# Splitting the first context and weight loads by contraction chunk, and the opening key projection that consumes them

A Trainium2 kernel in raw Bass, reviewed for correctness before it was run.

## The reference

~~~python
import numpy as np
import jax
import jax.numpy as jnp
def _softmax(x, axis=-1):
    return jax.nn.softmax(x, axis=axis)
def _gelu(x):
    return jax.nn.gelu(x, approximate=True)
def _silu(x):
    return jax.nn.silu(x)
def _sigmoid(x):
    return jax.nn.sigmoid(x)
def _layernorm(x, axis=-1, eps=1e-05):
    m = jnp.mean(x, axis=axis, keepdims=True)
    v = jnp.var(x, axis=axis, keepdims=True)
    return (x - m) / jnp.sqrt(v + eps)
def _scatter_add(tgt, idx, src, axis=0):
    return tgt.at[idx].add(src)
def _segment_sum(src, seg, n):
    return jax.ops.segment_sum(src, seg, n)
kernel_name = 'mk_flamingo_gated_d2_seqx_r4_4bfe82'
def setup_inputs(seed: int=0):
    np.random.seed(seed)
    _w = jnp.asarray
    def _rec_inputs():
        import jax
        import jax.numpy as jnp
        _rk = jax.random.key(seed)
        x = -0.0003929 + 0.9999 * jax.random.normal(jax.random.fold_in(_rk, 1), (4, 1024, 256), jnp.float32)
        _lenS = 1024 - jax.random.randint(jax.random.fold_in(_rk, 7), (4,), 0, max(1, 1024 // 4) + 1, jnp.int32)
        _lenS2 = 77 - jax.random.randint(jax.random.fold_in(_rk, 8), (4,), 0, max(1, 77 // 4) + 1, jnp.int32)
        _ctx_1024P = jax.random.normal(jax.random.fold_in(_rk, 11), (4, 16, 256), jnp.float32)
        _ctx_1024c = jax.random.dirichlet(jax.random.fold_in(_rk, 511), 0.3 * jnp.ones((16,), jnp.float32), (4, 77))
        _ctx_1024t = jnp.einsum('bsk,bkd->bsd', _ctx_1024c, _ctx_1024P)
        _ctx_1024t = _ctx_1024t * jax.lax.rsqrt(jnp.mean(jnp.square(_ctx_1024t)) + 1e-12) * 0.953939
        ctx_1024 = 4.13588e-05 + 0.999923 * (_ctx_1024t + 0.3 * jax.random.normal(jax.random.fold_in(_rk, 611), (4, 77, 256), jnp.float32))
        _validS = jnp.arange(1024)[None, :] < _lenS[:, None]
        _validS2 = jnp.arange(77)[None, :] < _lenS2[:, None]
        _causal = jnp.tril(jnp.ones((1024, 1024), dtype=bool))
        mask_BxS2_bf0 = jnp.logical_not(jnp.ones((4, 77), dtype=bool))
        _g = jax.random.normal(jax.random.fold_in(_rk, 9001), (2, 2), jnp.float32)
        _g = jnp.sign(_g) * jnp.maximum(jnp.abs(_g), 1.0) + (_g == 0) * 1.0
        g_xattn = _g[0]
        g_ffn = _g[1]
        return (x, ctx_1024, mask_BxS2_bf0, g_xattn, g_ffn)
    x, ctx_1024, mask_BxS2_bf0, g_xattn, g_ffn = _rec_inputs()
    def _L0_xattn_setup():
        import jax, jax.numpy as jnp
        import numpy as np
        H = 256
        B = 8
        L_CHAR = 512
        L_SUB = 256
        def _linear(x, W, b):
            return jnp.einsum('blh,oh->blo', x, W) + b
        def _interp_linear(x, out_len):
            L_in = x.shape[1]
            pos = (jnp.arange(out_len, dtype=x.dtype) + 0.5) * (L_in / out_len) - 0.5
            pos = jnp.clip(pos, 0.0, L_in - 1)
            lo = jnp.floor(pos).astype(jnp.int32)
            hi = jnp.minimum(lo + 1, L_in - 1)
            w = (pos - lo.astype(x.dtype))[None, :, None]
            return x[:, lo] * (1 - w) + x[:, hi] * w
        key = jax.random.key(seed)
        ks = jax.random.split(key, 18)
        s = 0.02
        inp = {'char_emb': jax.random.normal(ks[0], (B, L_CHAR, H), jnp.float32), 'subword_emb': jax.random.normal(ks[1], (B, L_SUB, H), jnp.float32)}
        names = ['Wq_c', 'Wk_s', 'Wv_s', 'Wq_s', 'Wk_c', 'Wv_c']
        for i, n in enumerate(names):
            inp[n] = jax.random.normal(ks[2 + 2 * i], (H, H), jnp.float32) * s
            inp['b' + n[1:]] = jax.random.normal(ks[3 + 2 * i], (H,), jnp.float32) * s
        inp['Wg'] = jax.random.normal(ks[14], (H, 2 * H), jnp.float32) * s
        inp['bg'] = jax.random.normal(ks[15], (H,), jnp.float32) * s
        return inp
    _L0_xattn_all = _L0_xattn_setup()
    _L0_xattn_in = {k: v for k, v in _L0_xattn_all.items() if k in ('Wq_c', 'bq_c', 'Wk_s', 'bk_s', 'Wv_s', 'bv_s', 'Wq_s', 'bq_s', 'Wk_c', 'bk_c', 'Wv_c', 'bv_c', 'Wg', 'bg')}
    del _L0_xattn_all
    def _L0_ffn_setup():
        import jax, jax.numpy as jnp
        import numpy as np
        B, S, D, H, DOUT, E, K = (4, 512, 256, 256, 256, 8, 2)
        key = jax.random.key(seed)
        k1, k2, k3, k4 = jax.random.split(key, 4)
        x = jax.random.normal(k1, (B, S, D), dtype=jnp.float32)
        Wr = jax.random.normal(k2, (D, E), dtype=jnp.float32) * 0.02
        Wi = jax.random.normal(k3, (E, D, H), dtype=jnp.float32) * 0.02
        Wo = jax.random.normal(k4, (E, H, DOUT), dtype=jnp.float32) * 0.02
        return {'x': x, 'Wr': Wr, 'Wi': Wi, 'Wo': Wo}
    _L0_ffn_all = _L0_ffn_setup()
    _L0_ffn_in = {k: v for k, v in _L0_ffn_all.items() if k in ('Wr', 'Wi', 'Wo')}
    del _L0_ffn_all
    def _L1_xattn_setup():
        import jax, jax.numpy as jnp
        import numpy as np
        B, LX, LY, D = (32, 256, 128, 256)
        key = jax.random.key(seed)
        k1, k2, k3, k4 = jax.random.split(key, 4)
        x = jax.random.normal(k1, (B, LX, D), dtype=jnp.float32)
        y = jax.random.normal(k2, (B, LY, D), dtype=jnp.float32)
        y_mask = jnp.zeros((B, LY), dtype=bool)
        W = jax.random.normal(k3, (D, D), dtype=jnp.float32) * (1.0 / np.sqrt(D))
        b = jax.random.normal(k4, (D,), dtype=jnp.float32) * 0.01
        return {'x': x, 'y': y, 'y_mask': y_mask, 'W': W, 'b': b}
    _L1_xattn_all = _L1_xattn_setup()
    _L1_xattn_in = {k: v for k, v in _L1_xattn_all.items() if k in ('W', 'b')}
    del _L1_xattn_all
    def _L1_ffn_setup():
        import jax, jax.numpy as jnp
        import numpy as np
        D_IN, D_HID = (256, 1024)
        def _ternary(key, shape):
            return jax.random.randint(key, shape, -1, 2).astype(jnp.float32)
        def _tlin(x, w, s):
            return jnp.einsum('bsi,oi->bso', x, w) * s
        key = jax.random.key(seed)
        ks = jax.random.split(key, 12)
        inv = lambda fan: 1.0 / np.sqrt(fan).astype(np.float32)
        return {'x': jax.random.normal(ks[0], (4, 512, D_IN), dtype=jnp.float32), 'w1_w': _ternary(ks[1], (D_HID, D_IN)), 'w1_s': jax.random.uniform(ks[2], (D_HID,), dtype=jnp.float32) * inv(D_IN), 'w2_w': _ternary(ks[3], (D_HID, D_IN)), 'w2_s': jax.random.uniform(ks[4], (D_HID,), dtype=jnp.float32) * inv(D_IN), 'h1_w': _ternary(ks[5], (D_HID, D_HID)), 'h1_s': jax.random.uniform(ks[6], (D_HID,), dtype=jnp.float32) * inv(D_HID), 'h2_w': _ternary(ks[7], (D_HID, D_HID)), 'h2_s': jax.random.uniform(ks[8], (D_HID,), dtype=jnp.float32) * inv(D_HID), 'w3_w': _ternary(ks[9], (D_IN, D_HID)), 'w3_s': jax.random.uniform(ks[10], (D_IN,), dtype=jnp.float32) * inv(D_HID)}
    _L1_ffn_all = _L1_ffn_setup()
    _L1_ffn_in = {k: v for k, v in _L1_ffn_all.items() if k in ('w1_w', 'w1_s', 'w2_w', 'w2_s', 'h1_w', 'h1_s', 'h2_w', 'h2_s', 'w3_w', 'w3_s')}
    del _L1_ffn_all
    return {'x': x, 'ctx_1024': ctx_1024, 'mask_BxS2_bf0': mask_BxS2_bf0, 'g_xattn': g_xattn, 'g_ffn': g_ffn, 'L0_xattn_Wq_c': _L0_xattn_in['Wq_c'], 'L0_xattn_bq_c': _L0_xattn_in['bq_c'], 'L0_xattn_Wk_s': _L0_xattn_in['Wk_s'], 'L0_xattn_bk_s': _L0_xattn_in['bk_s'], 'L0_xattn_Wv_s': _L0_xattn_in['Wv_s'], 'L0_xattn_bv_s': _L0_xattn_in['bv_s'], 'L0_xattn_Wq_s': _L0_xattn_in['Wq_s'], 'L0_xattn_bq_s': _L0_xattn_in['bq_s'], 'L0_xattn_Wk_c': _L0_xattn_in['Wk_c'], 'L0_xattn_bk_c': _L0_xattn_in['bk_c'], 'L0_xattn_Wv_c': _L0_xattn_in['Wv_c'], 'L0_xattn_bv_c': _L0_xattn_in['bv_c'], 'L0_xattn_Wg': _L0_xattn_in['Wg'], 'L0_xattn_bg': _L0_xattn_in['bg'], 'L0_ffn_Wr': _L0_ffn_in['Wr'], 'L0_ffn_Wi': _L0_ffn_in['Wi'], 'L0_ffn_Wo': _L0_ffn_in['Wo'], 'L1_xattn_W': _L1_xattn_in['W'], 'L1_xattn_b': _L1_xattn_in['b'], 'L1_ffn_w1_w': _L1_ffn_in['w1_w'], 'L1_ffn_w1_s': _L1_ffn_in['w1_s'], 'L1_ffn_w2_w': _L1_ffn_in['w2_w'], 'L1_ffn_w2_s': _L1_ffn_in['w2_s'], 'L1_ffn_h1_w': _L1_ffn_in['h1_w'], 'L1_ffn_h1_s': _L1_ffn_in['h1_s'], 'L1_ffn_h2_w': _L1_ffn_in['h2_w'], 'L1_ffn_h2_s': _L1_ffn_in['h2_s'], 'L1_ffn_w3_w': _L1_ffn_in['w3_w'], 'L1_ffn_w3_s': _L1_ffn_in['w3_s']}
def reference(x, ctx_1024, mask_BxS2_bf0, g_xattn, g_ffn, L0_xattn_Wq_c, L0_xattn_bq_c, L0_xattn_Wk_s, L0_xattn_bk_s, L0_xattn_Wv_s, L0_xattn_bv_s, L0_xattn_Wq_s, L0_xattn_bq_s, L0_xattn_Wk_c, L0_xattn_bk_c, L0_xattn_Wv_c, L0_xattn_bv_c, L0_xattn_Wg, L0_xattn_bg, L0_ffn_Wr, L0_ffn_Wi, L0_ffn_Wo, L1_xattn_W, L1_xattn_b, L1_ffn_w1_w, L1_ffn_w1_s, L1_ffn_w2_w, L1_ffn_w2_s, L1_ffn_h1_w, L1_ffn_h1_s, L1_ffn_h2_w, L1_ffn_h2_s, L1_ffn_w3_w, L1_ffn_w3_s):
    import jax
    import jax.numpy as jnp
    def _L0_xattn_ref(char_emb, subword_emb, Wq_c, bq_c, Wk_s, bk_s, Wv_s, bv_s, Wq_s, bq_s, Wk_c, bk_c, Wv_c, bv_c, Wg, bg):
        import jax, jax.numpy as jnp
        import numpy as np
        H = 256
        B = 8
        L_CHAR = 512
        L_SUB = 256
        def _linear(x, W, b):
            return jnp.einsum('blh,oh->blo', x, W) + b
        def _interp_linear(x, out_len):
            L_in = x.shape[1]
            pos = (jnp.arange(out_len, dtype=x.dtype) + 0.5) * (L_in / out_len) - 0.5
            pos = jnp.clip(pos, 0.0, L_in - 1)
            lo = jnp.floor(pos).astype(jnp.int32)
            hi = jnp.minimum(lo + 1, L_in - 1)
            w = (pos - lo.astype(x.dtype))[None, :, None]
            return x[:, lo] * (1 - w) + x[:, hi] * w
        h = char_emb.shape[-1]
        scale = 1.0 / jnp.sqrt(jnp.asarray(h, char_emb.dtype))
        Q_char = _linear(char_emb, Wq_c, bq_c)
        K_sub = _linear(subword_emb, Wk_s, bk_s)
        V_sub = _linear(subword_emb, Wv_s, bv_s)
        scores = jnp.einsum('bqh,bkh->bqk', Q_char, K_sub) * scale
        char2sub = jnp.einsum('bqk,bkh->bqh', jax.nn.softmax(scores, axis=-1), V_sub)
        Q_sub = _linear(subword_emb, Wq_s, bq_s)
        K_char = _linear(char_emb, Wk_c, bk_c)
        V_char = _linear(char_emb, Wv_c, bv_c)
        scores2 = jnp.einsum('bqh,bkh->bqk', Q_sub, K_char) * scale
        sub2char = jnp.einsum('bqk,bkh->bqh', jax.nn.softmax(scores2, axis=-1), V_char)
        L_char = char_emb.shape[1]
        if sub2char.shape[1] != L_char:
            sub2char = _interp_linear(sub2char, L_char)
        gate_in = jnp.concatenate([char2sub, sub2char], axis=-1)
        gate = jax.nn.sigmoid(jnp.einsum('blh,oh->blo', gate_in, Wg) + bg)
        return gate * char2sub + (1 - gate) * sub2char
    def _L0_ffn_ref(x, Wr, Wi, Wo):
        import jax, jax.numpy as jnp
        import numpy as np
        B, S, D, H, DOUT, E, K = (4, 512, 256, 256, 256, 8, 2)
        b, s, d = x.shape
        e_cnt, _, h = Wi.shape
        dout = Wo.shape[2]
        xf = x.reshape(-1, d)
        T = xf.shape[0]
        probs = jax.nn.softmax(xf @ Wr, axis=-1)
        topk_p, topk_i = jax.lax.top_k(probs, K)
        mask = topk_i[:, :, None] == jnp.arange(e_cnt)[None, None, :]
        hmix = jnp.zeros((T, K, h), dtype=xf.dtype)
        for e in range(e_cnt):
            he = xf @ Wi[e]
            hmix = hmix + jnp.where(mask[:, :, e][:, :, None], he[:, None, :], 0.0)
        o = jnp.zeros((T, K, dout), dtype=xf.dtype)
        for e in range(e_cnt):
            oe = jnp.einsum('tkh,hd->tkd', hmix, Wo[e])
            o = o + jnp.where(mask[:, :, e][:, :, None], oe, 0.0)
        out = jnp.sum(o * topk_p[:, :, None], axis=1)
        return out.reshape(b, s, dout)
    def _L1_xattn_ref(x, y, y_mask, W, b):
        import jax, jax.numpy as jnp
        import numpy as np
        B, LX, LY, D = (32, 256, 128, 256)
        x_proj = jax.nn.relu(jnp.einsum('bxd,ed->bxe', x, W) + b)
        y_proj = jax.nn.relu(jnp.einsum('byd,ed->bye', y, W) + b)
        scores = jnp.einsum('bxd,byd->bxy', x_proj, y_proj)
        scores = jnp.where(y_mask[:, None, :], -jnp.inf, scores)
        att = jax.nn.softmax(scores, axis=-1)
        return jnp.einsum('bxy,byd->bxd', att, y)
    def _L1_ffn_ref(x, w1_w, w1_s, w2_w, w2_s, h1_w, h1_s, h2_w, h2_s, w3_w, w3_s):
        import jax, jax.numpy as jnp
        import numpy as np
        D_IN, D_HID = (256, 1024)
        def _ternary(key, shape):
            return jax.random.randint(key, shape, -1, 2).astype(jnp.float32)
        def _tlin(x, w, s):
            return jnp.einsum('bsi,oi->bso', x, w) * s
        h = jax.nn.silu(_tlin(x, w1_w, w1_s)) * _tlin(x, w2_w, w2_s)
        h = jax.nn.gelu(_tlin(h, h1_w, h1_s), approximate=False)
        h = jax.nn.gelu(_tlin(h, h2_w, h2_s), approximate=False)
        return _tlin(h, w3_w, w3_s)
    x = x + jnp.tanh(g_xattn[0]) * _L0_xattn_ref(_layernorm(x, axis=-1), ctx_1024, L0_xattn_Wq_c, L0_xattn_bq_c, L0_xattn_Wk_s, L0_xattn_bk_s, L0_xattn_Wv_s, L0_xattn_bv_s, L0_xattn_Wq_s, L0_xattn_bq_s, L0_xattn_Wk_c, L0_xattn_bk_c, L0_xattn_Wv_c, L0_xattn_bv_c, L0_xattn_Wg, L0_xattn_bg)
    x = x + jnp.tanh(g_ffn[0]) * _L0_ffn_ref(_layernorm(x, axis=-1), L0_ffn_Wr, L0_ffn_Wi, L0_ffn_Wo)
    x = x + jnp.tanh(g_xattn[1]) * _L1_xattn_ref(_layernorm(x, axis=-1), ctx_1024, mask_BxS2_bf0, L1_xattn_W, L1_xattn_b)
    x = x + jnp.tanh(g_ffn[1]) * _L1_ffn_ref(_layernorm(x, axis=-1), L1_ffn_w1_w, L1_ffn_w1_s, L1_ffn_w2_w, L1_ffn_w2_s, L1_ffn_h1_w, L1_ffn_h1_s, L1_ffn_h2_w, L1_ffn_h2_s, L1_ffn_w3_w, L1_ffn_w3_s)
    return x
_drawn_inputs = setup_inputs
def setup_inputs(seed=0):
    import zlib
    import numpy as np
    out = dict(_drawn_inputs(seed))
    spreads = {'g_ffn': (-1.0, 0.2)}
    factors = {}
    for name, (base, spread) in spreads.items():
        noise = np.random.default_rng([zlib.crc32(name.encode()), seed]).standard_normal(out[name].shape)
        drawn = base * np.exp(spread * noise) if base else spread * noise
        out[name] = jnp.asarray(drawn.astype(out[name].dtype))
    for name, factor in factors.items():
        out[name] = (out[name] * factor).astype(out[name].dtype)
    return out
~~~

## The kernel before

This version passed the check below.

Parts that the change does not touch are left out, as marked.

~~~python
from contextlib import ExitStack
import numpy as np
import concourse.bass as bass
from concourse import mybir
F32 = mybir.dt.float32
F32R = mybir.dt.float32r
BF16 = mybir.dt.bfloat16
I32 = mybir.dt.int32
U8 = mybir.dt.uint8
U16 = mybir.dt.uint16
ALU = mybir.AluOpType
ACT = mybir.ActivationFunctionType
X = mybir.AxisListType.X
P = 128
B, S, D, L = 4, 1024, 256, 77
KC = D // P
JT = S // P
NT = B * JT
G = 4
NG = NT // G
GN = G * P
E = 8
HID = 1024
HC = HID // P
BL = B * L
NW = (2 * KC + 2 * HC) * HID + HC * D
PIECE = 1024
RING = 5
ND = 2
SORTS = [(1, 1), (2, 2)]
NS = len(SORTS)
NJ = [n * JT for b, n in SORTS]
TJ = [(b - 1) * JT for b, n in SORTS]
EB = [2 * n + E - 1 for n in NJ]
JM, EM = max(NJ), max(EB)
CHUNK = 4
NCK = [-(-n // CHUNK) for n in EB]
PAIRS = [-(-n // 2) for n in EB]
# ... lines 39 to 44 left out
SLICE = PIECE
NCHECK = NW // SLICE
EPS = 1e-5
FAR = -3.0e38
TAKEN = 3.0e38
SCALE = float(D) ** -0.5
COLS = ["bk_s", "bq_s", "bv_s", "bv_c", "bq_c", "bk_c", "b1"]
ROWS = ["bv_s", "bg", "bv_c"]
AW = ["Wk_sT", "Wq_sT", "Wq_c", "Wk_c", "Wv_sT", "WgT0", "Wv_cT", "WgT1", "Wv_c"]
XUPD_A = NT
STATS_A = 2 * B
UP_A = 0
def program(nc, d):
    ctx = ExitStack()
    with ctx:
# ... lines 60 to 71 left out
        def sem(name):
            return ctx.enter_context(nc.semaphore(name))
# ... lines 74 to 84 left out
        gh = place("small", "gate_half", [P, 1])
        cols = place("small", "bias_columns", [P, len(COLS), KC])
        sc1 = place("small", "mlp_scales", [P, 4, HC])
        sc3 = place("small", "mlp_out_scale", [P, D])
# ... lines 89 to 104 left out
        KT = place("weights", "keys_T", [P, KC, BL], at=cursor["weights"] - B * 2 * D * 4)
        QT = place("weights", "queries_T", [P, KC, BL])
        VVh = place("weights", "values_and_gate_high", [L, B, 2 * D], F32R,
                    at=cursor["weights"] - 2 * KC * BL * 4 + B * 2 * D * 4)
        IT = place("weights", "interpolation_T", [L, S], F32R)
        IT_f = place("weights", "interpolation_T_loaded", [L, S], at=cursor["weights"] - S * 4)
# ... lines 111 to 202 left out
        wk = room["work"][0]
        rows = place("work", "bias_rows", [L, len(ROWS), D])
        aw_at = cursor["work"]
        aw = place("work", "attention_weights", [P, len(AW), KC, D])
        dead_at = cursor["work"]
        ctxT = place("work", "context_T", [P, KC, BL])
        E1 = place("work", "probs", [P, JT, L], at=cursor["work"] - KC * BL * 4)
        ctxr = place("work", "context", [L, B, D])
        VT = place("work", "values_T", [P, KC, BL])
        P2T = place("work", "probs_back_T", [P, JT, L], at=cursor["work"] - KC * BL * 4)
        A12 = place("work", "score_maps_both", [P, KC, B, 2, L])
        maskT = place("work", "mask_T", [L, B], U8)
# ... lines 215 to 222 left out
        cursor["work"] += 2 * D * 4
        c12h = place("work", "score_biases_high", [2, 2, BL], F32R, at=cursor["work"] - 4 * D * 4)
        onef = place("work", "ones", [2, P])
        cursor["work"] += 4 * D * 4 - 2 * 1248 + 32 - P * 4
# ... lines 227 to 237 left out
        kept = cursor["work"]
        c12f = place("work", "score_biases", [2, 2, BL], at=kept - GN * 4)
        cursor["work"] = kept
        lg = place("work", "logits", [P, G, 2 * E])
# ... lines 242 to 280 left out
        PT = place("work", "probs_c_T", [L, GN], at=ud_at)
        EC = place("work", "probs_c", [P, G, L])
        w1t_at = cursor["work"]
        w1t = place("work", "context_weight", [P, KC, D])
        w1h = place("work", "context_weight_high", [P, KC, D], F32R, at=w1t_at)
        ypT = place("work", "context_projected_T", [P, KC, BL])
        mcol = place("work", "mask_bias", [L, B])
        ps = ctx.enter_context(nc.psum_tensor("psum", [P, 8, 512], F32))
        ctx_in = sem("context_T_loaded")
        aw0_in = sem("first_weight_loaded")
        cols_in = sem("bias_columns_loaded")
        small_in = sem("small_inputs_loaded")
        aw1_in = sem("second_weight_loaded")
        aw2_in = sem("map_weights_loaded")
        aw3_in = sem("other_weights_loaded")
        it_in = sem("interpolation_loaded")
        it_r = sem("interpolation_ready")
# ... lines 298 to 304 left out
        pstep = sem("pool_step_done")
        proj = sem("projection_in_psum")
        proj_v = sem("projection_saved_by_vector")
        proj_s = sem("projection_saved_by_scalar")
# ... lines 309 to 424 left out
        def row(name):
            return rows[:, ROWS.index(name), :]
        def wa(name):
            return aw[:, AW.index(name)]
        def of(t, i, *rest):
            return t[:, bass.ds(i, 1)].rearrange("p o c -> p (o c)")
        class Steps:
# ... lines 432 to 441 left out
            def enter(self, i, per):
                self.first = self.start + self.n
                self.start, self.n, self.per = self.first + i * per, 0, per
            def leave(self, passes):
                assert self.n == self.per, (self.n, self.per)
                self.start, self.n = self.first + passes * self.per, 0
        def sum_banks(b, j):
            return (2, 3) if b == B - 1 else (j % 2, 2 + j % 2)
        BANKS = (2, 0, 1)
        def bank_tiles(g):
            return range(3 * g, min(3 * g + 3, JT))
        def both(g):
            n = len(bank_tiles(g))
            return ps[:, 4 + g, 0:n * 2 * L].rearrange("p (j t c) -> p t j c", t=2, c=L)
        def turn_bank(g, j):
# ... lines 457 to 486 left out
        def pairs_before(c):
            s = sort_of_chunk(c)
            return Q0[s] + (c - CK0[s]) * 2
        def stores_of(h, s):
            return 16 * (CK0[s] + NCK[s]) // 2
        def ranked_in(n):
            return n if n < NS else None
        def ranked_n(s):
            return s
        def routed_in(n):
            return n // 2 if n % 2 == 0 and n // 2 < NS else None
        def gathers_after(n):
            return n % 2 == 0 and n + 2 < NG
        def added_in(n):
            return n // 2 if n % 2 == 1 and n // 2 < B - 1 else None
        def turn_after(n):
            return 1 if added_in(n) is None else 5
        def turns_at(s, w12, c):
            if s == 0:
                return c - 1 if w12 and 1 <= c <= 4 else None
            return (c - 1 if 1 <= c <= 4 else None) if w12 else (c + 4 if c < 4 else None)
        def logits_at(s, w12, c):
            if s == 0:
                return c - 2 if w12 and 2 <= c <= 5 else None
            return (c - 2 if 2 <= c <= 5 else None) if w12 else (c + 3 if 1 <= c < 5 else None)
        def steps_of(s):
            if s == 0:
                return {"copy": -2, "max": -1, "exp": 0, "mask": 0, "rank": 2, "coef": 1, "slots": 1, "tiles": 3}
            return {"copy": 4, "max": 5, "exp": 6, "mask": 6, "rank": 7, "coef": 6, "slots": 8, "tiles": 11}
        def first_pairs(s):
            return 2 if s == 0 else 0
        def pairs_at(s, c):
            if s == 0:
                return {3: (0, 1), 4: (2, 3, 4), 5: (5, 6), 6: (7, 8, 9), 7: (10, 11)}.get(c, ())
            return {1: (0, 1, 2), 2: (3, 4, 5), 3: (6, 7, 8), 4: (9, 10, 11), 5: (12, 13, 14), 6: (15, 16, 17),
                    7: (18, 19)}.get(c, ())
        def piece_of(stage, c):
            return {"w12": c // 2, "h1": 4 + c, "h2": 12 + c, "w3": 20 + c}[stage]
        def slot_of(n, piece):
            return (NCHECK * n + piece) % RING
        def loads_of(n, piece):
            return 16 * ((NCHECK * n + piece) // RING + 1)
        block = ctx.enter_context(nc.Block())
        @block.sync
        def _(sp):
            sp.dma_start(ctxT[:], d["ctxT"]).then_inc(ctx_in, 16)
            for t, n in ((cols, "cols"), (ident, "ident")):
                sp.dma_start(t[:], d[n]).then_inc(cols_in, 16)
            def load_x(b):
                sp.dma_start(x[:, b * JT:(b + 1) * JT, :], d["x"][b].rearrange("(p j) c -> p j c", p=P)
                             ).then_inc(x_in[b], 16)
            load_x(0)
            sp.dma_start(graw[:], d["gates"].partition_broadcast(P)).then_inc(small_in, 16)
            for t, n in ((ctxr, "ctx"), (maskT, "maskT"), (wr, "Wr"), (sc1, "scales")):
                sp.dma_start(t[:], d[n]).then_inc(small_in, 16)
            sp.dma_start(rows[:], d["rows"].partition_broadcast(L)).then_inc(small_in, 16)
            sp.dma_start(sc3[:], d["w3_s"].partition_broadcast(P)).then_inc(small_in, 16)
            sp.wait_ge(aw2_in, 16)
            sp.dma_start(wi[:], d["Wi"]).then_inc(exp_in, 16)
            sp.dma_start(wo[:], d["Wo"]).then_inc(exp_in, 16)
            for b in range(1, B):
                load_x(b)
            for i in range(NS):
                dst = slots[i].rearrange("(c p j) d -> p c (j d)", c=NCK[i], j=CHUNK)
                sp.dma_start(dst, d["zeros"].unsqueeze(1).broadcast_to([P, NCK[i], CHUNK * D])).then_inc(fill_done, 16)
            sp.wait_ge(r2_ps, 2 * B)
            sp.wait_ge(p1t_ps, 2 * B)
            sp.wait_ge(sl_r, B)
            for i in range(NCHECK - RING):
                if i >= 3:
                    sp.wait_ge(ck_r, i - 2)
                sp.dma_start(part[:, i % 3, :], d["mlp"][RING + i]).then_inc(part_in[i % 3], 16)
            sp.wait_ge(fin, NT)
            sp.wait_ge(th_r, NT)
            sp.wait_ge(xupd, NT)
            def store(n):
                sp.wait_ge(xupd, XUPD_A + G + n * G)
                sp.dma_start(d["out"][n], x[:, n * G:(n + 1) * G, :]).then_inc(out_done, 16)
            for t, n in ((tri, "tri"), (iota, "iota"), (wrb, "Wr")):
                sp.dma_start(t[:], d[n]).then_inc(tri_in, 16)
            def load_slots(s):
                sp.wait_ge(sc_done[s], 16 * 2 * NJ[s])
                for c in range(CK0[s], CK0[s] + NCK[s]):
                    if c - CK0[s] >= 2:
                        sp.wait_ge(xt_ps, pairs_before(c - 2) + 2)
                    n = chunk_tiles(c)
                    sp.dma_start(xs[:, c % 2, 0:n, :], chunk_rows(slots, c, n)).then_inc(xs_in[c % 2], 16)
            for n in range(NG):
                if n:
                    store(n - 1)
                if routed_in(n) is not None:
                    load_slots(routed_in(n))
            for j in range(G):
                sp.wait_ge(xupd, XUPD_A + 1 + j + (NG - 1) * G)
                sp.dma_start(d["out"][NG - 1, :, j, :], x[:, (NG - 1) * G + j, :]).then_inc(out_done, 16)
            sp.wait_ge(out_done, 16 * (NG - 1 + G))
        N_SMALL = 7 * 16
        N_COLS = 2 * 16
        @block.tensor
        def _(pe):
            mm = pe.matmul
            def transposes(src, slot, done):
                for k in range(KC):
                    last = pe.transpose(ps[:, slot, k * P:(k + 1) * P], src[:, k * P:(k + 1) * P], ident[:])
                last.then_inc(done, 1)
            def project(w, bank):
                for m in range(KC):
                    for k in range(KC):
                        last = mm(ps[:, bank + m, 0:BL], w[:, k, m * P:(m + 1) * P], ctxT[:, k, :],
                                  start=(k == 0), stop=(k == KC - 1))
                    last.then_inc(proj, 1)
            def score_map(w, src, bank):
                for m in range(KC):
                    for k in range(KC):
                        last = mm(ps[:, bank + m, 0:BL], wa(w)[:, k, m * P:(m + 1) * P], src[:, k, :],
                                  start=(k == 0), stop=(k == KC - 1))
                    last.then_inc(map_ps, 1)
            def score_biases():
                for n, (name, src) in enumerate((("bq_c", KT), ("bk_c", QT))):
                    for k in range(KC):
                        last = mm(ps[0:2, 6 + n, 0:BL], col(name, k).broadcast_to([P, 2]), src[:, k, :],
                                  start=(k == 0), stop=(k == KC - 1))
                last.then_inc(map_ps, 1)
            def values(b):
# ... lines 611 to 614 left out
                bank = 2 + b % 2
                for half, (src, w) in enumerate(((ctxT, "Wv_sT"), (VT, "WgT0"))):
                    o = ps[0:L, bank, half * D:(half + 1) * D]
                    for k in range(KC):
                        last = mm(o, src[:, k, b * L:(b + 1) * L], wa(w)[:, k, :], start=(k == 0), stop=(k == KC - 1))
                last.then_inc(val_ps, 1)
            def gate_product():
                pe.wait_ge(proj_s, 2)
                for m in range(KC):
                    for k in range(KC):
                        mm(ps[:, 0, m * D:(m + 1) * D], wa("Wv_c")[:, k, m * P:(m + 1) * P], wa("WgT1")[:, k, :],
                           start=(k == 0), stop=(k == KC - 1))
                for k in range(KC):
                    last = mm(ps[0:L, 1, 0:D], col("bv_c", k).broadcast_to([P, L]), wa("WgT1")[:, k, :],
                              start=(k == 0), stop=(k == KC - 1))
                last.then_inc(fw_ps, 1)
# ... lines 631 to 657 left out
            def a_both_scores(c, g):
# ... lines 659 to 666 left out
                tiles = bank_tiles(g)
                n = len(tiles)
                mm(ps[:, 4 + g, 0:n * 2 * L], oner[:],
                   c12[:, c].rearrange("p n c -> p (n c)").unsqueeze(1).broadcast_to([2, n, 2 * L]),
# ... lines 671 to 698 left out
            def a_sub2char(c):
# ... lines 700 to 702 left out
                for h, w in enumerate(("Wv_cT", "Wv_c")):
                    for k in range(KC):
                        last = mm(ps[0:L, 7, h * D:(h + 1) * D], t2T[:, k, :], wa(w)[:, k, :],
                                  start=(k == 0), stop=(k == KC - 1))
                last.then_inc(so_ps, 1)
# ... lines 708 to 715 left out
            def a_sum(b, j):
# ... lines 717 to 730 left out
                t = slice(j * P, (j + 1) * P)
                first, second = sum_banks(b, j)
                mm(ps[:, first, :], P1Th[0:L, t], VVh[0:L, b, :], start=True, stop=False)
                mm(ps[:, first, :], P1Th[0:L, t], VVl[0:L, b, :], start=False, stop=False)
                mm(ps[:, first, :], P1Tl[0:L, t], VVh[0:L, b, :], start=False, stop=False)
                mm(ps[:, first, D:2 * D], IT[0:L, t], SSh[0:L, b % 2, D:2 * D], start=False, stop=False)
                mm(ps[:, first, D:2 * D], IT[0:L, t], SSl[0:L, b % 2, D:2 * D], start=False, stop=True)
                mm(ps[:, second, 0:D], IT[0:L, t], SSh[0:L, b % 2, 0:D], start=True, stop=False)
                mm(ps[:, second, 0:D], IT[0:L, t], SSl[0:L, b % 2, 0:D], start=False, stop=True).then_inc(fin, 1)
# ... lines 740 to 744 left out
                    elif g == 0 and j == 2:
                        pe.wait_ge(rsr_r, B)
                    elif g == 0:
                        pe.wait_ge(sf_v, 2 * B)
                    else:
                        pe.wait_ge(xT_r, NT - 1 + j + G * g)
                    transposes(xn[:, s * G + j, :], turn_bank(g, j), tp)
            def b_route_T(g, s):
                pe.wait_ge(xT_r, NT + G + G * g)
                if g == 0:
                    pe.wait_ge(t2_v, B)
                n = 0
                for k in range(KC):
                    for a, c in ((xTh, wrh), (xTl, wrh), (xTh, wrl)):
                        last = mm(ps[0:E, route_bank(g), :], c[:, k, :], a[:, s, k, :],
                                  start=(n == 0), stop=(n == 3 * KC - 1))
                        n += 1
                last.then_inc(rt_ps, 1)
            def b_route(g, before):
                pe.wait_ge(rt_s, g + 1)
                if before is not None:
                    pe.wait_ge(lg_r, before + 1)
                else:
                    pe.wait_ge(sf_v, 2 * B)
                for j in range(G):
                    last = pe.transpose(ps[:, route_bank(g) + 1, j * E:(j + 1) * E], lgT[:, j * P:(j + 1) * P],
                                        ident[0:E, 0:E])
                last.then_inc(rb_ps, 1)
            def b_experts(g, s, i):
                j, pair = pair_of(i)
                pe.wait_ge(y_free, 1 + i + 4 * G * g)
                n = 0
                for k in range(KC):
                    for a, c in ((xTh, wexp_h), (xTh, wexp_l), (xTl, wexp_h)):
                        last = mm(ps[:, 4 + i % 4, :], a[:, s, k, j * P:(j + 1) * P],
                                  c[:, k, pair * 2 * D:(pair + 1) * 2 * D],
                                  start=(n == 0), stop=(n == 3 * KC - 1))
                        n += 1
                last.then_inc(y_ps, 1)
            def transpose_pair(src, pair, done):
                for k in range(KC):
                    for i in range(2):
                        last = pe.transpose(ps[:, pair, (2 * k + i) * P:(2 * k + i + 1) * P],
                                            src[:, 2 * pair + i, k * P:(k + 1) * P], ident[:])
                last.then_inc(done, 1)
            pe.wait_ge(ctx_in, 16)
            pe.wait_ge(aw0_in, 16)
            project(wa("Wk_sT"), 0)
            pe.wait_ge(aw1_in, 16)
            project(wa("Wq_sT"), 2)
            pe.wait_ge(aw2_in, 16)
            pe.wait_ge(proj_v, 2)
            score_map("Wq_c", KT, 4)
            pe.wait_ge(proj_v, 4)
            score_map("Wk_c", QT, 0)
            pe.wait_ge(cols_in, N_COLS)
            score_biases()
            pe.wait_ge(aw3_in, 32)
            project(wa("Wv_sT"), 2)
            pe.wait_ge(map_v, 4)
            project(w1t, 0)
            a_turn(0, range(JT))
            values(0)
            values(1)
            for g in BANKS:
                a_both_scores(0, g)
            values(2)
            values(3)
            a_max_T(0)
            gate_product()
            a_max_rows(0)
            for e in range(2):
                expert(e)
            a_pool(0, 0)
            expert(2)
            a_pool(0, 1)
            expert(3)
            a_sum_back(0)
            expert(4)
            a_sub2char(0)
            for e in range(5, E):
                expert(e)
                if e < E - 1:
                    a_turn(1, (2 * e - 10, 2 * e - 9))
            a_turn(1, range(4, JT))
            a_probs_T(0)
            pe.wait_ge(ex_l, E)
            pe.wait_ge(it_r, 1)
            for c in range(1, B):
                for g in BANKS[:2]:
                    a_both_scores(c, g)
                a_sum(c - 1, 0)
                a_both_scores(c, BANKS[2])
# ... lines 838 to 955 left out
            def stage_d(short):
# ... lines 957 to 963 left out
                def product(o, stationary, moving, last_k, n_k, k):
                    parts = [(a, b) for a in stationary for b in moving]
                    for i, (a, b) in enumerate(parts):
                        last = mm(o, a, b, start=(k == 0 and i == 0), stop=(k == n_k - 1 and i == len(parts) - 1))
                    return last
                def r_turn(s, p):
# ... lines 970 to 1111 left out
                                c_turn(n + 1)
                            if HC * layer + c == at + 1:
                                c_project(n + 1)
                            if HC * layer + c == at + 2:
                                c_scores_T(n + 1, b)
                            if HC * layer + c == at + 3:
                                c_scores(n + 1)
                            if HC * layer + c == at + 5:
                                c_probs_T(n + 1)
                            if HC * layer + c == at + 7:
                                c_attend(n + 1, b)
                    if b is not None:
                        pe.wait_ge(xupc, 1 + G * n + 2 * G)
                    def w3(j, ks):
                        for k in ks:
                            piece = piece_of("w3", k // 4)
                            if j == 0:
                                if k % 4 == 0:
                                    pe.wait_ge(ring_in[slot_of(n, piece)], loads_of(n, piece))
                                hidden_ready(n, 2, k)
                            w = piece_in(n, piece).rearrange("p (k o) -> p k o", k=4)
                            last = product(ps[:, 2 + j, 0:D], [t[:, k, j * P:(j + 1) * P] for t in ha],
                                           [w[:, k % 4, :]], None, HC, k)
                        return last
                    for j in range(2):
                        if s is not None:
                            pe.wait_ge(ye_r, Q0[s] + PAIRS[s] - 1 + j)
                        w3(j, range(HC - 1))
                    for j in range(2):
                        w3(j, (HC - 1,)).then_inc(d4_ps, 1)
                    if b is not None:
                        d_turn(n + 1)
                    for j in range(2, G):
                        w3(j, range(HC)).then_inc(d4_ps, 1)
                for n in range(NG - 1):
                    group(n, (n + 1) // 2)
                group(NG - 1, None)
            pe.wait_ge(fl_r, 1)
            long = pe.value_load(flag[:].bitcast(I32))
            with pe.If(long == 0):
                stage_d(True)
            with pe.Else():
                stage_d(False)
        @block.scalar
        def _(act):
            for first, end, done in ((0, 1, aw0_in), (1, 2, aw1_in), (2, 4, aw2_in), (4, len(AW), aw3_in)):
                act.dma_start(aw[:, first:end], d["aw"][:, first:end]).then_inc(done, 16)
            act.dma_start(w1t[:], d["w1T"]).then_inc(aw3_in, 16)
            act.dma_start(IT_f[:], d["interp"]).then_inc(it_in, 16)
            act.wait_ge(small_in, N_SMALL)
            act.activation(gt[:], graw[:], ACT.Tanh).then_inc(gate_ready, 1)
            def context_projected():
                for m in range(KC):
                    act.wait_ge(proj, 7 + m)
                    act.activation(ypT[:, m, :], ps[:, m, 0:BL], ACT.Relu, bias=col("b1", m)).then_inc(proj_s, 1)
            def values_high(b):
                act.wait_ge(val_v, 2 * b + 2)
                act.activation(VVh[0:L, b, :], vf[:, b % 2, :], ACT.Copy).then_inc(vh_r, 1)
            def expert(e):
                act.wait_ge(ex_ps, e + 1)
                act.activation(wexp_h[:, :, e * D:(e + 1) * D],
                               ps[:, (e + 2) % 4, :].rearrange("p (m c) -> p m c", m=KC), ACT.Copy).then_inc(ex_h, 1)
            def a_turn(c, tiles):
                for j in tiles[::2]:
                    act.wait_ge(tp, c * JT + (j + 2))
                    act.activation(xnT[:, :, j * P:(j + 2) * P],
                                   ps[:, 4 + j // 2 % 2, :].rearrange("p (k c) -> p k c", k=KC), ACT.Copy
                                   ).then_inc(xT_r, 2)
            def a_exp_back(c):
                for i, g in enumerate(BANKS):
                    t = slice(3 * g, 3 * g + len(bank_tiles(g)))
                    act.wait_ge(p2d_r, 3 * c + i + 1)
                    act.activation(P2T[:, t, :], P2T[:, t, :], ACT.Exp).then_inc(p2_r, 1)
            def a_exp(c, g):
                act.wait_ge(nm_r, 3 * c + BANKS.index(g) + 1)
                for i, j in enumerate(bank_tiles(g)):
                    act.activation(E1[:, j, :], both(g)[:, 0, i, :], ACT.Exp,
                                   bias=nm1[:, j:j + 1], scale=1.0, accum_out=rs1[:, j:j + 1]).then_inc(e1_r, 1)
            def a_normalise_probs(c, q):
                act.wait_ge(ri_r, 2 * c + (q + 1))
                for j in range(q * G, (q + 1) * G):
                    act.activation(E1[:, j, :], E1[:, j, :], ACT.Copy, scale=ri1[:, j:j + 1]).then_inc(e1n, 1)
            def a_probs_T(c):
                for q in range(2):
                    act.wait_ge(p1t_ps, 2 * c + (q + 1))
                    act.activation(P1Th[0:L, q * GN:(q + 1) * GN], ps[0:L, 4 + q, :], ACT.Copy).then_inc(p1t_v, 1)
            def a_pooled(c):
                act.wait_ge(r2_ps, 2 * c + 2)
                act.activation(t2T[:], ps[:, 6, 4 * L:(4 + KC) * L].rearrange("p (k c) -> p k c", k=KC), ACT.Copy
                               ).then_inc(t2_v, 1)
            def a_sub2char(c):
# ... lines 1203 to 1358 left out
            def stage_d(short):
                def turn(n):
                    for pair in range(2):
                        act.wait_ge(tp, XT0 + 1 + pair + 2 * n)
                        dst, done = (xdT_h, xh_r) if short else (xdT_f, xT_r)
                        act.activation(dst[:, :, 2 * pair * P:(2 * pair + 2) * P],
                                       ps[:, pair, :].rearrange("p (k c) -> p k c", k=KC), ACT.Copy
                                       ).then_inc(done, 1)
                def r_turn(s, p):
                    bank = 6 + p % 2 if p < 4 else 4 + p % 2
# ... lines 1369 to 1386 left out
                def s_save(q):
                    c, n = chunk_of(q), pair_tiles(q)
                    first, s = first_of(q), sort_of(q)
                    act.wait_ge(ye_ps, q + 1)
                    if q == Q0[s] and q:
                        act.wait_ge(cb_r, TJ[s])
                    if c >= 2 and first == 0:
                        act.wait_ge(st_done[c % 2], 16 * (c // 2))
                    act.activation(ys[:, c % 2, first:first + n, :].rearrange("p j c -> p (j c)"),
                                   ps[:, 2 + q % 2, 0:n * D], ACT.Copy).then_inc(ye_r, 1)
                    if first:
                        act.wait_ge(ye_r, q + 1)
                        act.dma_start(chunk_rows(yrows, c, CHUNK), ys[:, c % 2]).then_inc(st_done[c % 2], 16)
# ... lines 1400 to 1460 left out
        def _(dve):
# ... lines 1462 to 1469 left out
            def measure(tile, k):
                st.mark(dve.bn_stats(stat[:, k, :], of(x, tile)))
            def aggregate(t0, n, k, done):
                steps_alone()
                for j in range(n):
                    st.mark(dve.bn_aggr(agg[:, k + j, :], stat[:, k + j, :]))
                steps_alone()
                dve.tensor_copy(mv[:, bass.ds(t0, n), :], agg[:, k:k + n, :]).then_inc(done, 1)
            def normalise(tile, dst, done=xn_r):
                dve.tensor_scalar(dst, of(x, tile), mv[:, bass.ds(tile, 1), 0:1].rearrange("p o c -> p (o c)"),
                                  rstd[:, bass.ds(tile, 1)], ALU.subtract, ALU.mult).then_inc(done, 1)
            dve.memset(eps_t[:], EPS).then_inc(const_ready, 1)
            dve.memset(half_t[:], -0.5).then_inc(const_ready, 1)
# ... lines 1483 to 1488 left out
            def projected(n, dst, bias, bank):
                for m in range(KC):
                    dve.wait_ge(proj, 2 * n + m + 1)
                    dve.tensor_scalar(dst[:, m, :], ps[:, bank + m, 0:BL], col(bias, m), None, ALU.add
                                      ).then_inc(proj_v, 1)
            def gates():
# ... lines 1495 to 1512 left out
            def score_maps():
                for n, bank in enumerate((4, 0)):
                    for m in range(KC):
                        dve.wait_ge(map_ps, 2 * n + m + 1)
                        dve.tensor_scalar(A12[:, m, :, n, :], ps[:, bank + m, 0:BL].rearrange("p (b c) -> p b c", b=B),
                                          SCALE, None, ALU.mult).then_inc(map_v, 1)
                dve.wait_ge(map_ps, 5)
                st.link(dve.tensor_scalar(c12f[:], ps[0:2, 6:8, 0:BL], SCALE, None, ALU.mult))
                st.link(dve.tensor_copy(c12h[:], c12f[:]))
                st.link(dve.tensor_tensor(c12f[:], c12f[:], c12h[:].bitcast(F32), ALU.subtract))
# ... lines 1523 to 1539 left out
            def gate_product():
                dve.wait_ge(fw_ps, 1)
                dve.tensor_copy(wa("Wv_c"), ps[:, 0, :].rearrange("p (k c) -> p k c", k=KC)).then_inc(fw_v, 1)
                dve.tensor_copy(bvg[:], ps[0:L, 1, 0:D]).then_inc(fw_v, 1)
            def expert(e):
# ... lines 1545 to 1564 left out
            def a_less_max(c):
                dve.wait_ge(mb_ps, c + 1)
                st.link(dve.tensor_copy(mxl[:], ps[:, 7, P:P + L]))
                for i, g in enumerate(BANKS):
                    n = len(bank_tiles(g))
                    dve.wait_ge(e1_r, c * JT + (2, 5, JT)[i])
                    dve.tensor_tensor(P2T[:, 3 * g:3 * g + n, :], both(g)[:, 1],
                                      mxl[:].unsqueeze(1).broadcast_to([P, n, L]), ALU.add).then_inc(p2d_r, 1)
            def a_max(c, g):
                dve.wait_ge(s1b_ps, 3 * c + BANKS.index(g) + 1)
                dve.tensor_reduce(nm1[:, 3 * g:3 * g + len(bank_tiles(g))], both(g)[:, 0], X, ALU.max,
                                  negate=True).then_inc(nm_r, 1)
            def a_sums(c):
# ... lines 1578 to 1602 left out
            def a_sum(b, j):
                q, n = j % 2, b * JT + j
                first, second = sum_banks(b, j)
                dve.wait_ge(th_r, n + 1)
                if n >= 2:
                    wait_alone(xupd, n - 1)
                dve.scalar_tensor_tensor(ua[:, q, :], th[:, q, :], 1.0, ps[:, first, 0:D], ALU.add, ALU.mult
                                         ).then_inc(ua_r, 1)
                dve.scalar_tensor_tensor(ub[:, q, :], th[:, q, :], 1.0, ps[:, second, 0:D], ALU.subtract, ALU.mult
# ... lines 1612 to 1807 left out
            def check_weights():
                dve.wait_ge(ck_r, NCHECK)
                dve.tensor_reduce(lowcol[:], lowsum[:], X, ALU.add).then_inc(fl_v, 1)
            def b_pass(g, s, first=False):
                for m in range(G * E // 4):
                    if first:
                        a_sum(B - 1, m)
                        if m >= 2:
# ... lines 1816 to 1820 left out
                    b_add(g, s, m)
                    if m == 1 and first:
                        a_measure(B - 2, (5, 6, 7))
                    if m == 2:
# ... lines 1825 to 2094 left out
        def _(pool):
            st = Steps(pool, pstep)
            def invert(t0, n, n_stats, ready=stats, done=inv):
                pool.wait_ge(ready, n_stats)
                v = mv[:, bass.ds(t0, n), 1:2].rearrange("p t o -> p (t o)")
                st.link(pool.tensor_tensor(veps[:, bass.ds(t0, n)], v, eps_t[:, 0:n], ALU.add))
                pool.tensor_tensor(rstd[:, bass.ds(t0, n)], veps[:, bass.ds(t0, n)], half_t[:, 0:n], ALU.pow
                                   ).then_inc(done, 1)
            pool.wait_ge(const_ready, 4)
            invert(0, JT, 2, stats_1, inv_1)
# ... lines 2105 to 2206 left out
INV_A = 2 * B
# ... lines 2208 to 2217 left out
def kernel(**inputs):
# ... lines 2219 to 2225 left out
    def pieces(weights):
        w1, w2, h1, h2, w3 = weights
        first = np.stack([w1, w2], 1).reshape(P, 2, KC, HC // 2, 2, P).transpose(3, 0, 4, 1, 2, 5)
        hidden = [w.reshape(P, HC, HC, P).transpose(2, 0, 1, 3) for w in (h1, h2)]
        last = w3.reshape(P, 2, HC // 2, D).transpose(1, 0, 2, 3)
        return np.concatenate([w.reshape(-1, P, PIECE) for w in [first] + hidden + [last]])
    pre = "L0_xattn_"
    wg = a[pre + "Wg"]
    weights = {"Wk_sT": a[pre + "Wk_s"].T, "Wq_sT": a[pre + "Wq_s"].T, "Wv_sT": a[pre + "Wv_s"].T,
               "Wq_c": a[pre + "Wq_c"], "Wk_c": a[pre + "Wk_c"], "Wv_cT": a[pre + "Wv_c"].T, "Wv_c": a[pre + "Wv_c"],
               "WgT0": wg[:, :D].T, "WgT1": wg[:, D:].T, "W1T": a["L1_xattn_W"].T}
# ... lines 2237 to 2240 left out
    arrays = {
        "x": a["x"],
        "aw": np.stack([chunks(weights[n]) for n in AW], 1),
        "w1T": chunks(weights["W1T"]),
        "ctxT": chunks(ctxt.reshape(B * L, D).T),
# ... lines 2246 to 2263 left out
    d = {n: nc.dram_tensor("in_" + n, v.shape, mybir.dt.from_np(v.dtype), kind="ExternalInput").ap()
         for n, v in arrays.items()}
    d["out"] = nc.dram_tensor("out", (NG, P, G, D), F32, kind="ExternalOutput").ap()
    for n in ("slots", "yrows"):
        d[n] = [nc.dram_tensor(f"{n}_{b}", (NCK[b] * CHUNK * P, D), F32, kind="Internal").ap() for b in range(NS)]
# ... lines 2269 to 2273 left out
~~~

## The change

The first projection used to wait until all of `ctxT` and all of the first attention weight had been loaded. The change splits each of those two loads into `KC` pieces, one per contraction chunk. The projection is reordered so that `k` is the outer loop. The TensorEngine can then multiply chunk 0 while chunk 1 is still arriving, which shortens the kernel's start.

~~~diff
--- before.py
+++ after.py
@@ -528,9 +528,10 @@
             return 16 * ((NCHECK * n + piece) // RING + 1)
         block = ctx.enter_context(nc.Block())
         @block.sync
         def _(sp):
-            sp.dma_start(ctxT[:], d["ctxT"]).then_inc(ctx_in, 16)
+            for k in range(KC):
+                sp.dma_start(ctxT[:, k], d["ctxT"][:, k]).then_inc(ctx_in, 16)
             for t, n in ((cols, "cols"), (ident, "ident")):
                 sp.dma_start(t[:], d[n]).then_inc(cols_in, 16)
             def load_x(b):
                 sp.dma_start(x[:, b * JT:(b + 1) * JT, :], d["x"][b].rearrange("(p j) c -> p j c", p=P)
@@ -786,11 +787,16 @@
                     for i in range(2):
                         last = pe.transpose(ps[:, pair, (2 * k + i) * P:(2 * k + i + 1) * P],
                                             src[:, 2 * pair + i, k * P:(k + 1) * P], ident[:])
                 last.then_inc(done, 1)
-            pe.wait_ge(ctx_in, 16)
-            pe.wait_ge(aw0_in, 16)
-            project(wa("Wk_sT"), 0)
+            for k in range(KC):
+                pe.wait_ge(ctx_in, 16 * (k + 1))
+                pe.wait_ge(aw0_in, 16 * (k + 1))
+                for m in range(KC):
+                    last = mm(ps[:, m, 0:BL], wa("Wk_sT")[:, k, m * P:(m + 1) * P], ctxT[:, k, :],
+                              start=(k == 0), stop=(k == KC - 1))
+                    if k == KC - 1:
+                        last.then_inc(proj, 1)
             pe.wait_ge(aw1_in, 16)
             project(wa("Wq_sT"), 2)
             pe.wait_ge(aw2_in, 16)
             pe.wait_ge(proj_v, 2)
@@ -1153,9 +1159,11 @@
             with pe.Else():
                 stage_d(False)
         @block.scalar
         def _(act):
-            for first, end, done in ((0, 1, aw0_in), (1, 2, aw1_in), (2, 4, aw2_in), (4, len(AW), aw3_in)):
+            for k in range(KC):
+                act.dma_start(aw[:, 0, k], d["aw"][:, 0, k]).then_inc(aw0_in, 16)
+            for first, end, done in ((1, 2, aw1_in), (2, 4, aw2_in), (4, len(AW), aw3_in)):
                 act.dma_start(aw[:, first:end], d["aw"][:, first:end]).then_inc(done, 16)
             act.dma_start(w1t[:], d["w1T"]).then_inc(aw3_in, 16)
             act.dma_start(IT_f[:], d["interp"]).then_inc(it_in, 16)
             act.wait_ge(small_in, N_SMALL)
~~~

## The check

The check is the build for the chip, then a run in the instruction-level simulator with its race detector on. The run must end, and the outputs must be finite and agree with the reference within bounds. The ways it can end:

A. it passes
B. a data race: two accesses to the same memory (SBUF, PSUM or DRAM) that nothing orders, a PSUM bank conflict among them
C. a semaphore race: a wait that different increments can meet, or an increment or clear that is not ordered with a wait and can change what the wait sees
D. deadlock or hang: instructions wait on each other for ever, whether the build finds the cycle, the simulator stops, or the run times out
E. NaN or inf turns up in an output or on the way
F. wrong values: finite, but they differ from the reference by more than the check allows
G. a read of memory that was never written or still holds another tile's data, or an access out of bounds
H. the build refuses the kernel: no space, an operand or instruction that the hardware rules do not allow, or a check of the builder such as low-precision accumulation
I. the chip stops the program with an error

## The review, before the run

**Sizes.** `KC = 256 // 128 = 2` and `BL = 4 * 77 = 308`. The SP queue now issues two loads into `ctxT[:, 0]` and `ctxT[:, 1]`. The ACT queue issues two loads into `aw[:, 0, 0]` and `aw[:, 0, 1]`.

**Semaphores of the split loads (least trusted).** Both context pieces do `.then_inc(ctx_in, 16)` and both weight pieces do `.then_inc(aw0_in, 16)`. No wait stands between the two issues on either queue, so both DMAs of a pair are in flight together.

The TensorEngine first does `pe.wait_ge(ctx_in, 16 * (k + 1))` with k = 0, so the threshold is 16 while 32 are on their way. The intended meaning is "piece 0 has landed", but the semaphore only counts. A DMA's 16 is made of separate increments from up to 16 engines that finish independently. Piece 0 could have given 10 and piece 1 could have given 6.

The Trainium skill's page "DMA: Bandwidth & Descriptors" says that completion is not FIFO per issuing engine. It also says that two in-flight DMAs sharing a semaphore can pass the earlier one's threshold before its data has landed, and it asks for one semaphore per in-flight slot. Issuing both pieces from SP therefore does not make 16 mean piece 0. The same holds for `aw0_in`, whose pieces both come from ACT.

What follows the wait is a matmul reading `wa("Wk_sT")[:, 0, ...]` and `ctxT[:, 0, :]`. Nothing else orders those reads after piece 0's writes. At k = 1 the threshold is 32, the total of both, which is sound. Only the k = 0 waits are ambiguous.

The old code avoids this pattern wherever it can be seen:
- Weights issued in sequence on ACT have separate `aw0_in`, `aw1_in`, `aw2_in` and `aw3_in`.
- `x_in[b]`, `part_in[i % 3]` and `xs_in[c % 2]` are split by slot.
- Shared semaphores are waited at their full total: `N_COLS = 2 * 16`, `N_SMALL = 7 * 16` and `pe.wait_ge(aw3_in, 32)`.

A race detector that takes DMA completions on one queue as unordered should reject the new wait. It would most naturally report a wait that either increment can meet. It could instead report the unordered DMA write against the matmul read.

**PSUM accumulation.** The k-outer order keeps two groups open, but `ps[:, m, 0:BL]` puts them in banks 0 and 1. A `start` clears bits in its own bank only, so m = 1 cannot disturb m = 0. The 308 fp32 columns fit one bank of 512. Safe.

**`proj` counts.** Increments occur only at k = 1, for m = 0 and then m = 1. That is two, as `project(wa("Wk_sT"), 0)` gave. DVE's `proj` waits of `2 * n + m + 1` and ACT's `7 + m` keep their meaning. Bank m is complete at its increment.

**Later readers.** `project(wa("Wq_sT"), 2)` and the other `ctxT` readers shown follow on the TensorEngine after both 32 waits. Memory reused over `ctxT` (`E1`) is written only after a chain that passes through those projections. Safe.

**Shapes.** `ctxT[:, k]` is [128, 308], and `d["ctxT"][:, k]` should match it, since the unsplit copy used the whole tensors. `aw[:, 0, k]` and `d["aw"][:, 0, k]` are both [128, 256], with a contiguous last dim of 1 KiB. `for first, end, done in ((1, 2, aw1_in), ...)` still covers every remaining weight exactly once.

**Deadlock.** The thresholds 16 and 32 are reachable on both semaphores, and neither the SP nor the ACT queue gained a wait. A leftover wait of 16 elsewhere could not hang.

**Numerics.** Each output still adds k = 0 and then k = 1, so the sum is unchanged. If the simulator completes the DMAs in order, the values are right, and only the detector would object.

The remaining doubt is whether the detector trusts same-queue order. The care of the old code suggests that it does not.

A 14%, B 7%, C 75%, D 1%, E 1%, F 1%, G 1%, H 0%, I 0%.

Forecast: C

## The result

The version failed with a semaphore race.

~~~text
SemaphoreRace: PE (I-330) waits for semaphore $100 context_T_loaded >= 16, which can be met by SP (I-214) (incremented it to 16) and also by SP (I-215) (incremented it to 32): on hardware the wait may pass after either.
~~~

## The repair

A later version passed the same check. Against the failing version:

~~~diff
--- before.py
+++ after.py
@@ -281,18 +281,20 @@
         PT = place("work", "probs_c_T", [L, GN], at=ud_at)
         EC = place("work", "probs_c", [P, G, L])
         w1t_at = cursor["work"]
         w1t = place("work", "context_weight", [P, KC, D])
         w1h = place("work", "context_weight_high", [P, KC, D], F32R, at=w1t_at)
         ypT = place("work", "context_projected_T", [P, KC, BL])
         mcol = place("work", "mask_bias", [L, B])
         ps = ctx.enter_context(nc.psum_tensor("psum", [P, 8, 512], F32))
         ctx_in = sem("context_T_loaded")
+        ctx1_in = sem("context_T_second_half_loaded")
+        aw01_in = sem("first_weight_second_half_loaded")
         aw0_in = sem("first_weight_loaded")
         cols_in = sem("bias_columns_loaded")
         small_in = sem("small_inputs_loaded")
         aw1_in = sem("second_weight_loaded")
         aw2_in = sem("map_weights_loaded")
         aw3_in = sem("other_weights_loaded")
         it_in = sem("interpolation_loaded")
         it_r = sem("interpolation_ready")
         x_in = [sem(f"x_loaded_{b}") for b in range(B)]
@@ -524,19 +526,19 @@
             return {"w12": c // 2, "h1": 4 + c, "h2": 12 + c, "w3": 20 + c}[stage]
         def slot_of(n, piece):
             return (NCHECK * n + piece) % RING
         def loads_of(n, piece):
             return 16 * ((NCHECK * n + piece) // RING + 1)
         block = ctx.enter_context(nc.Block())
         @block.sync
         def _(sp):
             for k in range(KC):
-                sp.dma_start(ctxT[:, k], d["ctxT"][:, k]).then_inc(ctx_in, 16)
+                sp.dma_start(ctxT[:, k], d["ctxT"][:, k]).then_inc((ctx_in, ctx1_in)[k], 16)
             for t, n in ((cols, "cols"), (ident, "ident")):
                 sp.dma_start(t[:], d[n]).then_inc(cols_in, 16)
             def load_x(b):
                 sp.dma_start(x[:, b * JT:(b + 1) * JT, :], d["x"][b].rearrange("(p j) c -> p j c", p=P)
                              ).then_inc(x_in[b], 16)
             load_x(0)
             sp.dma_start(graw[:], d["gates"].partition_broadcast(P)).then_inc(small_in, 16)
             for t, n in ((ctxr, "ctx"), (maskT, "maskT"), (wr, "Wr"), (sc1, "scales")):
                 sp.dma_start(t[:], d[n]).then_inc(small_in, 16)
@@ -783,20 +785,20 @@
                         n += 1
                 last.then_inc(y_ps, 1)
             def transpose_pair(src, pair, done):
                 for k in range(KC):
                     for i in range(2):
                         last = pe.transpose(ps[:, pair, (2 * k + i) * P:(2 * k + i + 1) * P],
                                             src[:, 2 * pair + i, k * P:(k + 1) * P], ident[:])
                 last.then_inc(done, 1)
             for k in range(KC):
-                pe.wait_ge(ctx_in, 16 * (k + 1))
-                pe.wait_ge(aw0_in, 16 * (k + 1))
+                pe.wait_ge((ctx_in, ctx1_in)[k], 16)
+                pe.wait_ge((aw0_in, aw01_in)[k], 16)
                 for m in range(KC):
                     last = mm(ps[:, m, 0:BL], wa("Wk_sT")[:, k, m * P:(m + 1) * P], ctxT[:, k, :],
                               start=(k == 0), stop=(k == KC - 1))
                     if k == KC - 1:
                         last.then_inc(proj, 1)
             pe.wait_ge(aw1_in, 16)
             project(wa("Wq_sT"), 2)
             pe.wait_ge(aw2_in, 16)
             pe.wait_ge(proj_v, 2)
@@ -1155,19 +1157,19 @@
             pe.wait_ge(fl_r, 1)
             long = pe.value_load(flag[:].bitcast(I32))
             with pe.If(long == 0):
                 stage_d(True)
             with pe.Else():
                 stage_d(False)
         @block.scalar
         def _(act):
             for k in range(KC):
-                act.dma_start(aw[:, 0, k], d["aw"][:, 0, k]).then_inc(aw0_in, 16)
+                act.dma_start(aw[:, 0, k], d["aw"][:, 0, k]).then_inc((aw0_in, aw01_in)[k], 16)
             for first, end, done in ((1, 2, aw1_in), (2, 4, aw2_in), (4, len(AW), aw3_in)):
                 act.dma_start(aw[:, first:end], d["aw"][:, first:end]).then_inc(done, 16)
             act.dma_start(w1t[:], d["w1T"]).then_inc(aw3_in, 16)
             act.dma_start(IT_f[:], d["interp"]).then_inc(it_in, 16)
             act.wait_ge(small_in, N_SMALL)
             act.activation(gt[:], graw[:], ACT.Tanh).then_inc(gate_ready, 1)
             def context_projected():
                 for m in range(KC):
                     act.wait_ge(proj, 7 + m)
~~~

## Which parts matter

Each of these was run through the same check:

- only the part of the repair at lines 290 to 290 (from `aw0_in = sem("first_weight_loaded")`) of the failing version: failed with a semaphore race, as before
- the repair without its part at lines 533 to 533 (from `sp.dma_start(ctxT[:, k], d["ctxT"][:, k]).then_inc(ctx_in, 16)`) of the failing version: failed with a semaphore race, as before
- the repair without its part at lines 792 to 793 (from `pe.wait_ge(ctx_in, 16 * (k + 1))`) of the failing version: deadlocked ("DeadlockException: Deadlock detected! / simulate(): machine quiescent with 21 timeline(s) still parked — deadlock: /   core 0 I-11501: parked on SemWait { wait: SyncWait { sync_type: semaphore, id: 145, ant_name: Some("x_transposed_in_psum"), wait_mode: sem_ge_imm, wait_value: Some(2), wait_reg: None }, receive_overhead_ns: 4 }")
- the repair without its part at lines 1164 to 1164 (from `act.dma_start(aw[:, 0, k], d["aw"][:, 0, k]).then_inc(aw0_in, 16)`) of the failing version: failed with a semaphore race ("SemaphoreRace: PE (I-331) waits for semaphore $103 first_weight_loaded >= 16, which can be met by Activation (I-11491) (incremented it to 16) and also by Activation (I-11492) (incremented it to 32): on hardware the wait may pass after either.")

## Why

**The fault.** The change splits each of two loads in two and leaves both halves of each on one semaphore. On SP the loop runs `KC = 2` times and ends each issue with `.then_inc(ctx_in, 16)`. On ACT the loop does the same with `.then_inc(aw0_in, 16)`. No wait stands between the two issues on either queue, so both halves are in flight together.

The TensorEngine then runs `pe.wait_ge(ctx_in, 16 * (k + 1))`. At k = 0 the threshold is 16 and the two loads supply 32 in all. Either load's increment can satisfy 16, so the wait does not establish that `ctxT[:, 0]` has landed. The next matmul reads exactly that chunk. At k = 1 the threshold is 32, which only both loads together reach, so that wait is sound.

**The message.** The tool names `context_T_loaded >= 16`, which is the k = 0 threshold of `ctx_in`. It gives two candidates, SP (I-214), which brought the semaphore to 16, and SP (I-215), which brought it to 32. These are the only two increments of `ctx_in` in the code shown. Issue on the same queue did not count as an order between them.

**What the repair does.** It declares `ctx1_in` and `aw01_in`. The loads increment `(ctx_in, ctx1_in)[k]` and `(aw0_in, aw01_in)[k]`, and the TensorEngine waits for 16 on the matching one. Each semaphore now has one load behind it, so 16 means that this chunk has landed. This cures the fault: the order the matmul needs now exists, and the two halves still overlap.

**What the runs of parts decide.**
- The two new declarations alone change nothing; the same race is reported.
- Without the SP line, the `ctx_in` race remains.
- Without the ACT line, the report moves to `first_weight_loaded >= 16`, met by Activation (I-11491) or Activation (I-11492). So the weight pair carried the same fault, and the SP line together with the new waits had already removed the context one.
- Without the new waits, the program deadlocks. In code order, SP issues its two loads, and only one of them now increments `ctx_in`, to 16. The TensorEngine reaches the k = 1 wait, `ctx_in >= 32`, in its opening loop, and nothing will supply the rest. Its x transposes come later in its stream. The printed waiter on `x_transposed_in_psum >= 2` is therefore most likely one of the engines stuck behind it, though the line defining that semaphore is left out.

All three working parts are needed: the SP increments, the ACT increments and the waits. A run without the declarations was not made.

**Unrelated lines.** The repair leaves the k-outer matmul loop, its `start` and `stop` flags, the `proj` increments and the sliced load shapes as they were, and the version with them passes. The early start was not the fault.

**Not settled.** No output values of the failing version are shown. Whether the detector would also have reported the load against the matmul read is not shown either.

A smaller alternative would wait for 32 on both semaphores before the loop. That would give up the overlap; not run.

## On a chip

It could do harm on a chip: the first matmuls could read part of `ctxT[:, 0]` or of the weight's chunk 0 before it lands, giving silently wrong keys. This rests on the Trainium skill's page "DMA: Bandwidth & Descriptors", which reports stale data on trn2 when two loads in flight shared a semaphore and the wait was for the earlier one. No chip run of this kernel is shown.

## The review in hindsight

The review was right, in letter and in place. The deciding step was to ask what the number 16 proves: "The intended meaning is 'piece 0 has landed', but the semaphore only counts." It counted 32 increments in flight against a threshold of 16. It then refused to let issue from one queue stand in for an order of completion.

It limited the fault to the k = 0 waits and said the same of `aw0_in`. The run without the ACT line of the repair confirmed that second half.

It also compared the new wait with the old code's habits, separate semaphores or a wait for the full total. Those are two patterns that avoid the ambiguity, and the repair took the first. Its clearance of the k-outer accumulation and the `proj` counts is borne out by the passing version, which keeps both. No real flaw shows.

## What to carry to other kernels

When one load is split into pieces that are in flight together so that work can start early, give each piece its own semaphore, or wait only for the total of every increment in flight on the shared one. A threshold below the total in flight does not say which piece landed, even when one queue issued them all; the Trainium skill's page "DMA: Bandwidth & Descriptors" asks for one semaphore per in-flight slot. Change increments and waits together: here, new increments with the old waits deadlocked. Check every pair split in the same way, since the checker named only the first one.
